# A change to a kernel

A Trainium2 kernel in Tile for eight cores. Each change is traced through the code before it is run; then its result is given, and at the end why.

## The reference

~~~python
import numpy as np
import jax
import jax.numpy as jnp
def _softmax(x, axis=-1):
    return jax.nn.softmax(x, axis=axis)
def _gelu(x):
    return jax.nn.gelu(x, approximate=True)
def _silu(x):
    return jax.nn.silu(x)
def _sigmoid(x):
    return jax.nn.sigmoid(x)
def _layernorm(x, axis=-1, eps=1e-05):
    m = jnp.mean(x, axis=axis, keepdims=True)
    v = jnp.var(x, axis=axis, keepdims=True)
    return (x - m) / jnp.sqrt(v + eps)
def _scatter_add(tgt, idx, src, axis=0):
    return tgt.at[idx].add(src)
def _segment_sum(src, seg, n):
    return jax.ops.segment_sum(src, seg, n)
kernel_name = 'mk_recurrent_d1_jaxref_r4_062429'
def setup_float32(seed: int=0):
    np.random.seed(seed)
    _w = jnp.asarray
    def _L0_attn_setup():
        import jax, jax.numpy as jnp
        import numpy as np
        DIM = 256
        NUM_HEADS = 16
        DIM_HEAD = DIM // NUM_HEADS
        NORM = DIM_HEAD ** (-0.5)
        key = jax.random.key(0)
        k0, k1, k2, k3 = jax.random.split(key, 4)
        B, N = (2, 512)
        x = jax.random.normal(k0, (B, N, DIM), dtype=jnp.float32)
        Wq = jax.random.normal(k1, (NUM_HEADS, DIM_HEAD, DIM_HEAD), dtype=jnp.float32) * DIM_HEAD ** (-0.5)
        Wp = jax.random.normal(k2, (DIM, DIM), dtype=jnp.float32) * DIM ** (-0.5)
        bp = jax.random.normal(k3, (DIM,), dtype=jnp.float32) * 0.01
        return {'x': x, 'Wq': Wq, 'Wp': Wp, 'bp': bp}
    _L0_attn_in = _L0_attn_setup()
    def _L0_ffn_setup():
        import jax, jax.numpy as jnp
        import numpy as np
        import math
        BETA = 0.9
        THRESHOLD = 1.0
        NUM_STEPS = 5
        ALPHA = 2.0
        @jax.custom_vjp
        def spike_fn(u):
            return (u > 0).astype(u.dtype)
        def _spike_fwd(u):
            return (spike_fn(u), u)
        def _spike_bwd(u, g):
            s = jnp.pi / 2.0 * ALPHA * u
            return (g * (ALPHA / 2.0) / (1.0 + s * s),)
        spike_fn.defvjp(_spike_fwd, _spike_bwd)
        key = jax.random.key(0)
        k1, k2, k3 = jax.random.split(key, 3)
        n_embd = 256
        x = jax.random.normal(k1, (4, 512, n_embd), dtype=jnp.float32)
        W_fc = jax.random.normal(k2, (4 * n_embd, n_embd), dtype=jnp.float32) / math.sqrt(n_embd)
        W_proj = jax.random.normal(k3, (n_embd, 4 * n_embd), dtype=jnp.float32) / math.sqrt(4 * n_embd)
        return {'x': x, 'W_fc': W_fc, 'W_proj': W_proj}
    _L0_ffn_in = _L0_ffn_setup()
    _d = {'L0_attn_x': _L0_attn_in['x'], 'L0_attn_Wq': _L0_attn_in['Wq'], 'L0_attn_Wp': _L0_attn_in['Wp'], 'L0_attn_bp': _L0_attn_in['bp'], 'L0_ffn_W_fc': _L0_ffn_in['W_fc'], 'L0_ffn_W_proj': _L0_ffn_in['W_proj']}
    _x0 = _d['L0_attn_x']
    _d['L0_attn_x'] = jax.random.normal(jax.random.fold_in(jax.random.key(0), 1), (16, 1024, 256), dtype=_x0.dtype)
    del _x0
    return _d
def reference_float32(L0_attn_x, L0_attn_Wq, L0_attn_Wp, L0_attn_bp, L0_ffn_W_fc, L0_ffn_W_proj):
    def _L0_attn_ref(x, Wq, Wp, bp):
        import jax, jax.numpy as jnp
        import numpy as np
        DIM = 256
        NUM_HEADS = 16
        DIM_HEAD = DIM // NUM_HEADS
        NORM = DIM_HEAD ** (-0.5)
        B, N, D = x.shape
        xh = x.reshape(B, N, NUM_HEADS, DIM_HEAD)
        q = jnp.einsum('bnhd,hed->bnhe', xh, Wq)
        scores = jnp.einsum('bnhe,bmhe->bhnm', q, q)
        scores = scores / NORM
        attn = jax.nn.softmax(scores, axis=-1)
        res = jnp.einsum('bhnm,bmhe->bnhe', attn, q)
        y = res.reshape(B, N, D)
        y = y @ Wp.T + bp
        return y
    def _L0_ffn_ref(x, W_fc, W_proj):
        import jax, jax.numpy as jnp
        import numpy as np
        import math
        BETA = 0.9
        THRESHOLD = 1.0
        NUM_STEPS = 5
        ALPHA = 2.0
        @jax.custom_vjp
        def spike_fn(u):
            return (u > 0).astype(u.dtype)
        def _spike_fwd(u):
            return (spike_fn(u), u)
        def _spike_bwd(u, g):
            s = jnp.pi / 2.0 * ALPHA * u
            return (g * (ALPHA / 2.0) / (1.0 + s * s),)
        spike_fn.defvjp(_spike_fwd, _spike_bwd)
        h = jnp.square(jax.nn.relu(jnp.einsum('bsd,fd->bsf', x, W_fc)))
        y = jnp.einsum('bsf,df->bsd', h, W_proj)
        def step(mem, _):
            reset = jax.lax.stop_gradient(spike_fn(mem - THRESHOLD))
            mem_new = BETA * mem + y - reset * THRESHOLD
            spk = spike_fn(mem_new - THRESHOLD)
            return (mem_new, spk)
        mem0 = jnp.zeros_like(y)
        _, spks = jax.lax.scan(step, mem0, None, length=NUM_STEPS)
        return jnp.sum(spks, axis=0) / NUM_STEPS
    x = L0_attn_x
    xn = _layernorm(x, axis=-1)
    s = _L0_attn_ref(xn, L0_attn_Wq, L0_attn_Wp, L0_attn_bp)
    g = _silu(_L0_ffn_ref(xn, L0_ffn_W_fc, L0_ffn_W_proj))
    x = x + s * g
    return x
_drawn_inputs = setup_float32
def setup_float32(seed=0):
    import zlib
    import numpy as np
    out = dict(_drawn_inputs(seed))
    spreads = {}
    factors = {'L0_attn_bp': 8.0}
    for name, (base, spread) in spreads.items():
        noise = np.random.default_rng([zlib.crc32(name.encode()), seed]).standard_normal(out[name].shape)
        drawn = base * np.exp(spread * noise) if base else spread * noise
        out[name] = jnp.asarray(drawn.astype(out[name].dtype))
    for name, factor in factors.items():
        out[name] = (out[name] * factor).astype(out[name].dtype)
    return out
def setup_inputs():
    return {k: jnp.asarray(v).astype(jnp.bfloat16) for k, v in setup_float32(0).items()}
def reference(**inputs):
    out = reference_float32(**{k: v.astype(jnp.float32) for k, v in inputs.items()})
    return jax.tree.map(lambda v: v.astype(jnp.bfloat16), out)
~~~

## The kernel

This version passes the check below.

~~~python
import concourse.bass as bass
from concourse import mybir
from concourse.masks import make_identity
A = mybir.ActivationFunctionType
O = mybir.AluOpType
BF = mybir.dt.bfloat16
F32 = mybir.dt.float32
I32 = mybir.dt.int32
AX = mybir.AxisListType
LIMIT = 129.0
CHUNKS = [(0, 0, 512), (0, 512, 512), (1, 0, 512), (1, 512, 256), (1, 768, 128), (1, 896, 128)]
def input_shard_spec():
    return {"L0_attn_x": (("core_a", "core_b", "hbm"), None, None)}
def kernel(tc, ins, outs):
    nc = tc.nc
    x, wq, wp, bp = ins["L0_attn_x"], ins["L0_attn_Wq"], ins["L0_attn_Wp"], ins["L0_attn_bp"]
    wfc, wpj = ins["L0_ffn_W_fc"], ins["L0_ffn_W_proj"]
    out = outs[0]
    PS = bass.MemoryType.PSUM
    with (
        nc.allow_low_precision(reason="bf16 operands of matmuls"),
        tc.tile_pool(name="one", bufs=1) as one,
        tc.tile_pool(name="work", bufs=2) as work,
        tc.tile_pool(name="big", bufs=1) as big,
        tc.tile_pool(name="rp", bufs=3) as rp,
        tc.tile_pool(name="ep", bufs=8) as ep,
        tc.tile_pool(name="ps_s", bufs=2, space=PS) as ps_s,
        tc.tile_pool(name="ps_o", bufs=1, space=PS) as ps_o,
        tc.tile_pool(name="ps_m", bufs=1, space=PS) as ps_m,
    ):
        xs = one.tile([128, 2, 8, 256], BF, name="xs")
        xv = [x[b, :, :].rearrange("(p j) d -> p j d", j=8) for b in range(2)]
        wq_s = one.tile([128, 2, 16], BF, name="wq_s")
        nc.sync.dma_start(out=xs[:, 0, 0:4, :], in_=xv[0][:, 0:4, :])
        nc.scalar.dma_start(out=wq_s[:], in_=wq[:, :, :].rearrange("(a h) e d -> (h e) a d", a=2))
        nc.sync.dma_start(out=xs[:, 0, 4:8, :], in_=xv[0][:, 4:8, :])
        wfc_s = one.tile([128, 8, 256], BF, name="wfc_s")
        wpj_s = one.tile([128, 2, 1024], BF, name="wpj_s")
        wp_s = one.tile([128, 2, 256], BF, name="wp_s")
        bp_s = one.tile([128, 256], BF, name="bp_s")
        def late_loads():
            for t in (xs[:, 1, 0, 0:1], wfc_s[:, 0, 0:1], wpj_s[:, 0, 0:1], wp_s[:, 0, 0:1]):
                nc.gpsimd.tensor_copy(out=t, in_=qt[:, 0, 0, 0:1])
            nc.sync.dma_start(out=xs[:, 1], in_=xv[1])
            nc.sync.dma_start(out=wfc_s[:], in_=wfc[:, :].rearrange("(c p) d -> p c d", p=128))
            nc.sync.dma_start(out=wpj_s[:], in_=wpj[:, :].rearrange("(c p) f -> p c f", p=128))
            nc.sync.dma_start(out=wp_s[:], in_=wp[:, :].rearrange("(c p) d -> p c d", p=128))
            nc.gpsimd.memset(bp_s[:], 0.0)
            nc.sync.dma_start(out=bp_s[0:1, :], in_=bp[:].unsqueeze(0))
        nc.scalar.preload_act_table(A.Sqrt)
        eps = one.tile([128, 1], F32, name="eps")
        nc.gpsimd.memset(eps[:], 1e-5)
        ident = one.tile([128, 128], BF, name="ident")
        make_identity(nc, ident[:])
        bmask = one.tile([128, 8, 16], BF, name="bmask")
        nc.gpsimd.memset(bmask[:], 1.0)
        nc.gpsimd.affine_select(out=bmask[:], in_=bmask[:], compare_op=O.is_ge, fill=0.0,
                                base=0, pattern=[[-16, 8], [0, 16]], channel_multiplier=1)
        nc.gpsimd.affine_select(out=bmask[:], in_=bmask[:], compare_op=O.is_ge, fill=0.0,
                                base=15, pattern=[[16, 8], [0, 16]], channel_multiplier=-1)
        wblk = one.tile([128, 4, 4, 32], BF, name="wblk")
        nc.gpsimd.memset(wblk[:], 0.0)
        sel = one.tile([128, 128], BF, name="sel")
        nc.gpsimd.memset(sel[:], 0.0)
        bias_k = one.tile([128, 1], F32, name="bias_k")
        rowmask = one.tile([128, 1], F32, name="rowmask")
        nc.gpsimd.memset(rowmask[:], 0.0)
        for j in range(4):
            nc.gpsimd.memset(sel[32 * j:32 * j + 32, 32 * j + 16:32 * j + 17], -1.0)
            nc.gpsimd.memset(bias_k[32 * j:32 * j + 32, :], 1.0)
            nc.gpsimd.memset(bias_k[32 * j:32 * j + 16, :], 0.0)
            nc.gpsimd.memset(rowmask[32 * j:32 * j + 16, :], 1.0)
        ones1 = one.tile([128, 128], BF, name="ones1")
        va = one.tile([128, 2, 8, 16, 32], BF, name="va")
        def va_pad(b):
            nc.gpsimd.memset(va[:, b, :, :, 16:32].bitcast(F32), 0.0)
            nc.gpsimd.memset(va[:, b, :, :, 16:17], 1.0)
        def late_constants():
            nc.gpsimd.memset(ones1[:], 0.0)
            nc.gpsimd.memset(ones1[0:1, :], 1.0)
            nc.gpsimd.memset(cneg[:].bitcast(F32), 0.0)
            va_pad(1)
        def soon():
            return tc.high_priority(300)
        def misc(shape, dt):
            return ps_m.tile(shape, dt, name="m", tag="m")
        wexp = one.tile([128, 2, 8, 16], BF, name="wexp")
        wv = one.tile([128, 2, 128], BF, name="wv")
        def build_wq():
            pw = misc([128, 2, 128], BF)
            for a in range(2):
                nc.gpsimd.tensor_tensor(out=wexp[:, a], in0=wq_s[:, a, :].unsqueeze(1).broadcast_to([128, 8, 16]), in1=bmask[:], op=O.mult)
                nc.tensor.transpose(pw[:, a, :], wexp[:, a].rearrange("p h d -> p (h d)"), ident[:])
            nc.scalar.copy(out=wv[:], in_=pw[:])
            for a in range(2):
                nc.gpsimd.tensor_copy(out=wblk[:, 2 * a:2 * a + 2, :, 0:16],
                                      in_=wv[:, a, :].rearrange("p (g h e) -> p g h e", g=2, h=4))
        xnt = one.tile([128, 2, 2, 1024], BF, name="xnt")
        def ln_stats(b, st, js=range(8)):
            if js[0] == 0:
                st["stats"] = work.tile([128, 8, 6], F32, name="stats")
                st["mv"] = work.tile([128, 8, 2], F32, name="mv")
            for j in js:
                nc.vector.bn_stats(out=st["stats"][:, j, :], in_=xs[:, b, j, :])
            for j in js:
                nc.vector.bn_aggr(out=st["mv"][:, j, :], in_=st["stats"][:, j, :])
        def ln_rstd(b, st):
            mv = st["mv"]
            v = work.tile([128, 8], F32, name="v")
            y = work.tile([128, 8], F32, name="rstd")
            nv = work.tile([128, 8], F32, name="nv")
            nmr = work.tile([128, 8], F32, name="nmr")
            ii = work.tile([128, 8], I32, name="ii")
            tt = work.tile([128, 8], F32, name="tt")
            nc.vector.tensor_scalar(out=v[:], in0=mv[:, :, 1], scalar1=1e-5, scalar2=None, op0=O.add)
            nc.vector.tensor_scalar(out=ii[:], in0=v[:].bitcast(I32), scalar1=1, scalar2=None, op0=O.logical_shift_right)
            nc.vector.tensor_scalar(out=y[:].bitcast(I32), in0=ii[:], scalar1=-1.0, scalar2=float(0x5F3759DF), op0=O.mult, op1=O.add)
            nc.vector.tensor_scalar(out=nv[:], in0=v[:], scalar1=-0.5, scalar2=None, op0=O.mult)
            for _ in range(3):
                nc.vector.tensor_tensor(out=tt[:], in0=y[:], in1=y[:], op=O.mult)
                nc.vector.tensor_tensor(out=tt[:], in0=tt[:], in1=nv[:], op=O.mult)
                nc.vector.scalar_tensor_tensor(out=y[:], in0=tt[:], scalar=1.5, in1=y[:], op0=O.add, op1=O.mult)
            nc.vector.scalar_tensor_tensor(out=nmr[:], in0=mv[:, :, 0], scalar=-1.0, in1=y[:], op0=O.mult, op1=O.mult)
            st["rstd"], st["nmr"] = y, nmr
            st["xn"] = big.tile([128, 8, 256], BF, name="xn")
        def ln_rstd_act(st, js):
            if js[0] == 0:
                for n in ("std", "rstd", "nmr"):
                    st[n] = work.tile([128, 8], F32, name=n)
                st["xn"] = big.tile([128, 8, 256], BF, name="xn")
            sl = slice(js[0], js[-1] + 1)
            nc.scalar.activation(st["std"][:, sl], st["mv"][:, sl, 1], A.Sqrt, bias=eps[:])
            nc.vector.reciprocal(out=st["rstd"][:, sl], in_=st["std"][:, sl])
            nc.vector.scalar_tensor_tensor(out=st["nmr"][:, sl], in0=st["mv"][:, sl, 0], scalar=-1.0, in1=st["rstd"][:, sl], op0=O.mult, op1=O.mult)
        def ln_apply(b, st, js, eng):
            for j in js:
                if eng is nc.scalar:
                    nc.scalar.activation(st["xn"][:, j, :], xs[:, b, j, :], A.Identity, scale=st["rstd"][:, j:j + 1], bias=st["nmr"][:, j:j + 1])
                else:
                    eng.tensor_scalar(out=st["xn"][:, j, :], in0=xs[:, b, j, :], scalar1=st["mv"][:, j, 0:1], scalar2=st["rstd"][:, j:j + 1],
                                      op0=O.subtract, op1=O.mult)
        def ln_transpose(b, st, a, ps, eng, js=range(8)):
            for j in js:
                nc.tensor.transpose(ps[:, j, :], st["xn"][:, j, 128 * a:128 * a + 128], ident[:])
            o, i = xnt[:, b, a, 128 * js[0]:128 * js[-1] + 128], ps[:, js[0]:js[-1] + 1, :].rearrange("p j t -> p (j t)")
            if eng is nc.scalar:
                nc.scalar.copy(out=o, in_=i)
            else:
                nc.vector.tensor_copy(out=o, in_=i)
        kt = one.tile([128, 2, 4, 1024], BF, name="kt")
        qt = one.tile([128, 2, 4, 1024], BF, name="qt")
        def proj_k(b, g, c, eng, ps=None):
            cs = slice(512 * c, 512 * c + 512)
            pk = ps if ps is not None else misc([128, 512], F32)[:]
            nc.tensor.matmul(pk, lhsT=wblk[:, g].rearrange("p h e -> p (h e)"), rhs=xnt[:, b, g // 2, cs], start=True, stop=True)
            if eng is nc.scalar:
                nc.scalar.activation(kt[:, b, g, cs], pk, A.Identity, bias=bias_k[:])
            else:
                with soon():
                    nc.vector.tensor_scalar(out=kt[:, b, g, cs], in0=pk, scalar1=bias_k[:], scalar2=None, op0=O.add)
        qmin = one.tile([128, 2, 4, 2], F32, name="qmin")
        sqs = {}
        def square(b, g, c, eng):
            sq = work.tile([128, 512], BF, name="sq")
            cs = slice(512 * c, 512 * c + 512)
            with soon():
                eng.tensor_tensor(out=sq[:], in0=kt[:, b, g, cs], in1=kt[:, b, g, cs], op=O.mult)
            sqs[b, g, c] = sq
        def proj_q(b, g, c, ps=None):
            cs = slice(512 * c, 512 * c + 512)
            pq = ps if ps is not None else misc([128, 512], F32)[:]
            nc.tensor.matmul(pq, lhsT=wblk[:, g].rearrange("p h e -> p (h e)"), rhs=xnt[:, b, g // 2, cs], start=True, stop=False)
            nc.tensor.matmul(pq, lhsT=sel[:], rhs=sqs.pop((b, g, c))[:], start=False, stop=True)
            with soon():
                nc.vector.tensor_scalar(out=qt[:, b, g, cs], in0=pq, scalar1=0.0, scalar2=None, op0=O.add, op1=O.min, accum_out=qmin[:, b, g, c:c + 1])
        flag = one.tile([1, 8], I32, name="flag")
        m128 = one.tile([128, 8], BF, name="m128")
        m1 = one.tile([1, 8], F32, name="m1")
        cmax = one.tile([128, 8, 4, 2], F32, name="cmax")
        cneg = one.tile([128, 8, 128], BF, name="cneg")
        chi = one.tile([128, 8, 4], F32, name="chi")
        checks = []
        def check(b, gs):
            s = len(checks)
            checks.append((b, gs))
            nc.vector.tensor_reduce(out=m128[:, s:s + 1], in_=qmin[:, b, gs[0]:gs[-1] + 1, :], axis=AX.XY, op=O.min)
            pm = misc([1, 128], BF)
            nc.tensor.transpose(pm[:], m128[:, s:s + 1], ident[:])
            with soon():
                nc.vector.tensor_reduce(out=m1[:, s:s + 1], in_=pm[:], axis=AX.X, op=O.min)
            nc.vector.tensor_scalar(out=flag[:, s:s + 1], in0=m1[:, s:s + 1], scalar1=-16.0 - LIMIT, scalar2=None, op0=O.is_lt)
        def true_max(s):
            b, gs = checks[s]
            for g in gs:
                for j in range(8):
                    for h in range(4):
                        for mh in range(2):
                            ps = misc([128, 512], F32)
                            rows = slice(32 * h, 32 * h + 16)
                            nc.tensor.matmul(ps[:], lhsT=qt[rows, b, g, 128 * j:128 * j + 128], rhs=kt[rows, b, g, 512 * mh:512 * mh + 512], start=True, stop=True)
                            nc.vector.tensor_reduce(out=cmax[:, j, h, mh:mh + 1], in_=ps[:], axis=AX.X, op=O.max)
                nc.vector.tensor_reduce(out=chi[:], in_=cmax[:], axis=AX.X, op=O.max)
                cv = cneg[:].rearrange("p j (h e) -> p j h e", e=32)
                nc.vector.tensor_scalar(out=cv[:, :, :, 16], in0=chi[:], scalar1=-1.0, scalar2=None, op0=O.mult)
                nc.vector.scalar_tensor_tensor(out=cv[:, :, :, 17], in0=chi[:], scalar=-1.0, in1=cv[:, :, :, 16], op0=O.mult, op1=O.subtract)
                for j in range(8):
                    pt = misc([128, 128], BF)
                    nc.tensor.transpose(pt[:], cneg[:, j, :], ident[:])
                    qs = qt[:, b, g, 128 * j:128 * j + 128]
                    nc.vector.scalar_tensor_tensor(out=qs, in0=qs, scalar=rowmask[:], in1=pt[:], op0=O.mult, op1=O.add)
        def guard(s):
            fl = flag[0:1, s:s + 1]
            unsafe = nc.values_load(fl, engines=(mybir.EngineType.PE, mybir.EngineType.DVE), min_val=0, max_val=1)
            with tc.If(unsafe, preferred_fallthrough_block=False):
                true_max(s)
        def proj_v(b, a, q, eng, ps=None):
            pv = ps if ps is not None else misc([128, 4, 128], F32)[:]
            for k in range(4):
                j = 4 * q + k
                nc.tensor.matmul(pv[:, k, :], lhsT=xnt[:, b, a, 128 * j:128 * j + 128], rhs=wv[:, a, :], start=True, stop=True)
            o, i = va[:, b, 4 * q:4 * q + 4, 8 * a:8 * a + 8, 0:16], pv.rearrange("p k (h e) -> p k h e", h=8)
            if eng is nc.scalar:
                nc.scalar.copy(out=o, in_=i)
            else:
                with soon():
                    nc.vector.tensor_copy(out=o, in_=i)
        wfct = one.tile([128, 2, 1024], BF, name="wfct")
        wpjt = one.tile([128, 8, 256], BF, name="wpjt")
        wpt = one.tile([128, 2, 256], BF, name="wpt")
        def load_wfc(a):
            pt = misc([128, 8, 128], BF)
            for c in range(8):
                nc.tensor.transpose(pt[:, c, :], wfc_s[:, c, 128 * a:128 * a + 128], ident[:])
            nc.vector.tensor_copy(out=wfct[:, a, :], in_=pt[:].rearrange("p c f -> p (c f)"))
        def load_wpj(a):
            pt = misc([128, 8, 128], BF)
            for c in range(8):
                nc.tensor.transpose(pt[:, c, :], wpj_s[:, a, 128 * c:128 * c + 128], ident[:])
            nc.vector.tensor_copy(out=wpjt[:, :, 128 * a:128 * a + 128], in_=pt[:])
        def load_wp():
            pt = misc([128, 2, 2, 128], BF)
            for a in range(2):
                for c in range(2):
                    nc.tensor.transpose(pt[:, a, c, :], wp_s[:, c, 128 * a:128 * a + 128], ident[:])
            nc.vector.tensor_copy(out=wpt[:], in_=pt[:].rearrange("p a c d -> p a (c d)"))
        gate = one.tile([128, 16, 256], BF, name="gate")
        fst = {}
        def ffn_fc(b, c, f):
            if f == 0:
                fst["h"] = work.tile([128, 8, 512], BF, name="h")
            h = fst["h"]
            ph = misc([128, 512], F32)
            for a in range(2):
                nc.tensor.matmul(ph[:], lhsT=wfct[:, a, 128 * f:128 * f + 128], rhs=xnt[:, b, a, 512 * c:512 * c + 512], start=(a == 0), stop=(a == 1))
            r = rp.tile([128, 512], F32, name="r")
            with soon():
                nc.vector.tensor_scalar(out=r[:], in0=ph[:], scalar1=0.0, scalar2=None, op0=O.max)
            nc.gpsimd.tensor_tensor(out=h[:, f, :], in0=r[:], in1=r[:], op=O.mult)
        def ffn_y(b, c, k, part):
            h = fst["h"]
            if part == 0:
                fst["py"] = misc([128, 2, 256], F32)
            py = fst["py"]
            i = part // 2
            for f in range(4 * (part % 2), 4 * (part % 2) + 4):
                nc.tensor.matmul(py[:, i, :], lhsT=h[:, f, 128 * (2 * k + i):128 * (2 * k + i) + 128], rhs=wpjt[:, f, :], start=(f == 0), stop=(f == 7))
        def ffn_y2(b, c, k):
            py = fst["py"]
            y = work.tile([128, 512], F32, name="y")
            with soon():
                nc.vector.tensor_copy(out=y[:], in_=py[:].rearrange("p a d -> p (a d)"))
            cnt = work.tile([128, 512], BF, name="cnt")
            st = {"y": y, "mem": y, "cnt": cnt}
            vq.append((lif_start, (st,)))
            for _ in range(4):
                for i in range(3):
                    vq.append((lif_step, (st, i)))
            vq.append((lif_gate, (st, b, c, k)))
            blocks.append(st)
        def lif_start(st):
            nc.vector.tensor_scalar(out=st["cnt"][:], in0=st["y"][:], scalar1=1.0, scalar2=None, op0=O.is_gt)
        def lif_step(st, i):
            y, mem, cnt = st["y"], st["mem"], st["cnt"]
            if i == 0:
                st["u"] = work.tile([128, 512], F32, name="u")
                nc.vector.scalar_tensor_tensor(out=st["u"][:], in0=mem[:], scalar=0.9, in1=y[:], op0=O.mult, op1=O.add)
            elif i == 1:
                nxt = work.tile([128, 512], F32, name="mem")
                nc.vector.scalar_tensor_tensor(out=nxt[:], in0=mem[:], scalar=1.0, in1=st["u"][:], op0=O.is_gt, op1=O.subtract, reverse1=True)
                st["mem"] = nxt
            else:
                nc.vector.scalar_tensor_tensor(out=cnt[:], in0=mem[:], scalar=1.0, in1=cnt[:], op0=O.is_gt, op1=O.add)
        def lif_gate(st, b, c, k):
            cnt = st["cnt"]
            th = work.tile([128, 512], BF, name="th")
            nc.scalar.activation(th[:], cnt[:], A.Tanh, scale=0.1)
            t0 = b * 8 + 4 * c + 2 * k
            nc.vector.scalar_tensor_tensor(out=gate[:, t0:t0 + 2, :].rearrange("p a d -> p (a d)"), in0=th[:], scalar=1.0, in1=cnt[:], op0=O.add, op1=O.mult)
            blocks.remove(st)
            gates.add((b, c, k))
        state = {}
        def finish_group(ch, gs):
            w = ch[2]
            po = state.pop("po")
            rn = state["rn"]
            normalise(ch, gs, rn, po)
            if gs[-1] == 3:
                state.pop("rn")
        def normalise(ch, gs, rn, po):
            nt, ng = ch[2] // 128, len(gs)
            pc = po
            if ch != CHUNKS[-1]:
                pc = work.tile([128, nt, 4 * ng, 17], F32, name="pc")
                with soon():
                    nc.vector.tensor_copy(out=pc[:], in_=po[:, :, :, 0:17])
            rc = work.tile([128, nt, 4 * ng], F32, name="rc")
            nc.vector.reciprocal(out=rc[:], in_=pc[:, :, :, 16])
            nc.vector.tensor_tensor(out=rn[:, :, 64 * gs[0]:64 * gs[0] + 64 * ng].rearrange("p n (h e) -> p n h e", e=16), in0=pc[:, :, :, 0:16],
                                    in1=rc[:].unsqueeze(3).broadcast_to([128, nt, 4 * ng, 16]), op=O.mult)
            if gs[-1] == 3:
                ready.append((ch, rn))
        def chunk_ready():
            if not ready:
                return False
            b, t0, w = ready[0][0]
            return all((b, t // 512, (t % 512) // 256) in gates for t in range(t0, t0 + w, 128))
        def chunk_stages(ch, rn):
            b, t0, w = ch
            nt = w // 128
            j0 = t0 // 128
            kk = min(nt, 2)
            st = {}
            out_st = []
            def turn(k):
                if k == 0:
                    st["mine"] = work.tile([128, nt, 256], BF, name="mine")
                pr = misc([128, 2, kk, 128], BF)
                for a in range(2):
                    for n in range(kk):
                        nc.tensor.transpose(pr[:, a, n, :], rn[:, k + n, 128 * a:128 * a + 128], ident[:])
                st["rt"] = rt = work.tile([128, 2, kk * 128], BF, name="rt")
                with soon():
                    nc.vector.tensor_copy(out=rt[:], in_=pr[:].rearrange("p a n t -> p a (n t)"))
            def project(k):
                rt, mine = st["rt"], st["mine"]
                py = ps_s.tile([128, kk, 256], F32, name="py", tag="s") if ch == CHUNKS[-1] else misc([128, kk, 256], F32)
                for n in range(kk):
                    nc.tensor.matmul(py[:, n, :], lhsT=ones1[:], rhs=bp_s[:], start=True, stop=False)
                    for a in range(2):
                        nc.tensor.matmul(py[:, n, :], lhsT=rt[:, a, 128 * n:128 * n + 128], rhs=wpt[:, a, :], start=False, stop=(a == 1))
                sg = work.tile([128, kk, 256], F32, name="sg")
                j = j0 + k
                with soon():
                    nc.vector.scalar_tensor_tensor(out=sg[:], in0=py[:], scalar=0.1, in1=gate[:, b * 8 + j:b * 8 + j + kk, :], op0=O.mult, op1=O.mult)
                nc.vector.tensor_tensor(out=mine[:, k:k + kk, :], in0=sg[:], in1=xs[:, b, j:j + kk, :], op=O.add)
                send(k)
            def send(k):
                mine = st["mine"][:, k:k + kk, :]
                last = ch == CHUNKS[-1]
                every = big.tile([128, 8, kk * 256], BF, name="every", tag="every")
                with tc.collective(replica_groups=[list(range(8))], shared_outs=[every[:]], sems=1) as cc:
                    (recv,) = cc.sems
                    inc = cc.remote_dma_broadcast_einops(every[:], mine.rearrange("p n d -> p (n d)"), remote_sem=recv, repeat="R p f -> S p R f")
                    cc.wait_inc(recv, inc, acquire=[every[:]])
                ov = out[:, :, :].rearrange("(r b) (p j) d -> b p r j d", b=2, j=8)[b]
                for r, eng in ((0, nc.sync), (4, nc.scalar if last else nc.sync)):
                    eng.dma_start(out=ov[:, r:r + 4, j0 + k:j0 + k + kk, :], in_=every[:, r:r + 4, :].rearrange("p r (j d) -> p r j d", d=256))
            for k in range(0, nt, kk):
                out_st += [(turn, (k,)), (project, (k,))]
            return out_st
        units = []
        for ch in CHUNKS:
            nm = 512 // ch[2]
            units += [(ch, g, m, nm, h) for g in range(4) for m in range(0, 8, nm) for h in range(4)]
        tiles, first_tile = [], {}
        while units:
            n = 3
            for u in units[:n]:
                first_tile.setdefault((u[0], u[1]), len(tiles))
            tiles.append(units[:n])
            units = units[n:]
        def scores(i):
            tl = tiles[i]
            st = ps_s.tile([128, 1536], F32, name="st", tag="s")
            with tc.high_priority(400):
                for k in range(max(u[3] for u in tl)):
                    for i, ((b, t0, w), g, m, nm, h) in enumerate(tl):
                        if k < nm:
                            o = 512 * i + w * k
                            nc.tensor.matmul(st[:, o:o + w], lhsT=kt[32 * h:32 * h + 32, b, g, 128 * (m + k):128 * (m + k) + 128],
                                             rhs=qt[32 * h:32 * h + 32, b, g, t0:t0 + w], start=True, stop=True)
            e = ep.tile([128, 1536], BF, name="e")
            n = 512 * len(tl)
            nc.scalar.activation(e[:, :n], st[:, :n], A.Exp, scale=4.0)
            return e
        def pv_matmuls(tl, e):
            for i, (ch, g, m, nm, h) in enumerate(tl):
                b, t0, w = ch
                nt = w // 128
                ng = 4 // nt
                gl = g % ng
                first = m == 0 and h == 0 and gl == 0
                if first:
                    state["po"] = ps_o.tile([128, nt, 4 * ng, 32], F32, name="po", tag="po")
                    if g == 0:
                        state["rn"] = work.tile([128, nt, 256], BF, name="rn")
                po = state["po"]
                for k in range(nm):
                    for n in range(nt):
                        o = 512 * i + w * k + 128 * n
                        nc.tensor.matmul(po[:, n, 4 * gl + h, :], lhsT=e[:, o:o + 128], rhs=va[:, b, m + k, 4 * g + h, :],
                                         start=(first and k == 0 and n == 0), stop=(m + k == 7), skip_group_check=True)
                if m + nm == 8 and h == 3 and gl == ng - 1:
                    finish_group(ch, list(range(g - ng + 1, g + 1)))
        vq, blocks, pq, ready, gates = [], [], [], [], set()
        st0, st1 = {}, {}
        build_wq()
        va_pad(0)
        pt0 = ps_s.tile([128, 8, 128], BF, name="pt0", tag="s")
        ph0 = ps_s.tile([128, 3, 512], F32, name="ph0", tag="s")
        pq1 = ps_o.tile([128, 512], F32, name="pq1", tag="po")
        for c in range(2):
            js = list(range(4 * c, 4 * c + 4))
            ln_stats(0, st0, js)
            ln_rstd_act(st0, js)
            ln_apply(0, st0, js[:3], nc.vector)
            ln_apply(0, st0, js[3:], nc.scalar)
            ln_transpose(0, st0, 0, pt0[:], nc.vector, js)
            proj_k(0, 0, c, nc.scalar, ps=ph0[:, c, :])
            square(0, 0, c, nc.vector)
            proj_q(0, 0, c, ps=ph0[:, 2, :] if c == 0 else pq1[:])
        check(0, [0])
        warm = one.tile([128, 1], F32, name="warm")
        nc.scalar.activation(warm[:], kt[:, 0, 0, 1023:1024], A.Exp, scale=0.0)
        for q in range(2):
            proj_v(0, 0, q, nc.scalar, ps=ph0[:, q, :].rearrange("p (k f) -> p k f", k=4))
        guard(0)
        late_loads()
        late_constants()
        LATE = 10**6
        bg = []
        COST = {proj_k: 1350, proj_v: 1450}
        def put(due, f, *a, cond=None, pre=None, cost=None):
            bg.append((due, cond, pre, f, a, cost or COST.get(f, 1550)))
        c0, c1, c2 = CHUNKS[:3]
        def tile_of(ch, g):
            return first_tile[ch, g]
        def put_kq(b, g, due):
            for c in range(2):
                put(due, proj_k, b, g, c, nc.vector)
            for c in range(2):
                put(due, proj_q, b, g, c, pre=(square, (b, g, c, nc.vector)))
        def put_ffn(b, c, due):
            for f in range(8):
                put(due, ffn_fc, b, c, f)
            for k in range(2):
                for part in range(4):
                    put(due, lambda k=k, part=part: [ffn_y(b, c, k, part), ffn_y2(b, c, k) if part == 3 else None],
                        cond=(lambda: len(blocks) < 2))
        guards = []
        now = {"i": -1, "free": 0}
        def put_check(due, b, gs):
            def f():
                check(b, gs)
                guards.append((min(now["i"] + 3, due), len(checks) - 1))
            put(due - 1, f)
        due = tile_of(c0, 1) - 3
        put_kq(0, 1, due - 1)
        put_check(due, 0, [1])
        due = tile_of(c0, 2) - 3
        put(due - 1, lambda: ln_transpose(0, st0, 1, misc([128, 8, 128], BF)[:], nc.vector))
        put_kq(0, 2, due - 1)
        put_check(due, 0, [2])
        for q in range(2):
            put(due + 1, proj_v, 0, 1, q, nc.vector)
        due = tile_of(c0, 3) - 3
        put_kq(0, 3, due - 1)
        put_check(due, 0, [3])
        for j in range(8):
            vq.append((ln_stats, (1, st1, [j])))
        vq.append((ln_rstd, (1, st1)))
        for js in ([0, 1, 2, 3], [4, 5, 6, 7]):
            vq.append((ln_apply, (1, st1, js, nc.vector)))
        vq.append((lambda: gates.add("ln1"), ()))
        for a in range(2):
            put(LATE, lambda a=a: ln_transpose(1, st1, a, misc([128, 8, 128], BF)[:], nc.vector), cond=lambda: "ln1" in gates)
        for f in (load_wfc, load_wpj):
            for a in range(2):
                put(LATE, f, a)
        put(LATE, load_wp)
        put_ffn(0, 0, LATE)
        due = tile_of(c2, 0) - 3
        for a in range(2):
            for q in range(2):
                put(due - 1, proj_v, 1, a, q, nc.vector)
        for g in range(4):
            put_kq(1, g, due - 1)
            put_check(due, 1, [g])
        put_ffn(0, 1, LATE)
        put_ffn(1, 0, LATE)
        put_ffn(1, 1, LATE)
        def pop_bg():
            f, a, cost = bg.pop(0)[3:]
            f(*a)
            now["free"] = max(now["free"], 1331 * now["i"]) + cost
            if bg and bg[0][2] is not None:
                bg[0][2][0](*bg[0][2][1])
        es = [scores(0), scores(1)]
        for i, tl in enumerate(tiles):
            now["i"] = i
            while guards and guards[0][0] <= i:
                guard(guards.pop(0)[1])
            if i + 2 < len(tiles):
                es.append(scores(i + 2))
            pv_matmuls(tl, es[i])
            if chunk_ready() and not pq:
                pq.extend(chunk_stages(*ready.pop(0)))
            if now["free"] < 1331 * (i + 1):
                if pq:
                    f, a = pq.pop(0)
                    f(*a)
                    now["free"] = max(now["free"], 1331 * i) + 1400
                elif bg and (bg[0][1] is None or bg[0][1]()):
                    pop_bg()
            while any(c[0] <= i + 1 for c in bg):
                pop_bg()
            for _ in range(2 if len(vq) > 14 else 1):
                if vq:
                    f, a = vq.pop(0)
                    f(*a)
        assert not bg and not vq, (len(bg), len(vq))
        while pq or ready:
            if not pq:
                pq.extend(chunk_stages(*ready.pop(0)))
            f, a = pq.pop(0)
            f(*a)
~~~

## The check

Each version is built for the chip and then run in the instruction-level simulator with its race detector on. The run must end, and the outputs must be finite and agree with the reference within bounds. A version can fail by a data race, a semaphore race, a deadlock, NaN or inf, wrong values, a read of memory that it has not written, or a refusal by the build. The simulator fills memory that was never written with NaN and refuses most reads of bytes that still belong to an earlier tile. Tile gives a tile its slot at its first write; tiles of one tag take their slots in the order in which the code first writes them, while other ready work may be reordered; a deadlock over slots is found when the kernel is built. The race detector takes semaphore waits and drains, with what follows from them, as order. Queue order serves between TensorE's matmuls and transposes, except in the row-tile case below; on another engine it does not order a compute instruction's write after an earlier compute instruction's read, whatever the distance. It also counts as data races, when nothing orders them, two engines on one PSUM bank and 32-partition quadrant, reads included; two matmuls from different row tiles of one tiling mode into one bank and quadrant; and two Pool instructions in which different Q7 cores both read or both write the same 16 partitions, the cores being counted from each operand's start partition. A wait on an engine's compute instruction covers its earlier compute instructions. Most reads of SBUF or PSUM bytes last written under another tensor's name are refused, padding included.

## Change 1, to the kernel above

~~~diff
--- before.py
+++ after.py
@@ -7,7 +7,7 @@
 F32 = mybir.dt.float32
 I32 = mybir.dt.int32
 AX = mybir.AxisListType
-LIMIT = 129.0
+LIMIT = 60.0
 CHUNKS = [(0, 0, 512), (0, 512, 512), (1, 0, 512), (1, 512, 256), (1, 768, 128), (1, 896, 128)]
 def input_shard_spec():
     return {"L0_attn_x": (("core_a", "core_b", "hbm"), None, None)}
~~~

### Trace

1. The diff has one hunk. `LIMIT = 129.0` becomes `LIMIT = 60.0`. The name is used once, in `check`, as `scalar1=-16.0 - LIMIT` with `O.is_lt`, so the threshold on `m1` moves from -145 to -76. It touches `flag`, and through `guard` the branch around `true_max`. No shape, tag, pool, bank or semaphore is altered.

2. What `m1` holds. `proj_k` adds `bias_k`, so rows 32h+16 to 32h+31 of `kt` are 1. `sel` puts -1 in column 32j+16, so row 32h+16 of `qt` is -(|q|²+16). Rows 17 to 31 are 0. `qmin` and `m1` take minima, so the flag is 1 when some |q|² in the group exceeds LIMIT. The old bound is 129, the new one 60.

3. Is the exponent still safe without the branch? The score is q_n·q_m - |q_n|² - 16, at most |q_m|²/4 - 16. At 60 that is -1, so exp's argument is at most -4. A lower limit only makes the untaken path safer. The question moves to whether the branch is now taken.

4. Size of |q|². Entries of `Wq` have variance 1/16 and a layernormed row has variance 1, so the mean is 16. The eigenvalues of WᵀW sum to about 16 and their squares to about 32, giving a deviation near 8; the largest is about 3.4. Passing 60 takes a top component near 3.7 deviations, less with help from the others: roughly 5e-4 to 1e-3 per vector. `check(0, [0])` sees 1024 tokens times 4 heads, 4096 vectors, on each of eight cores. A few per core are expected, so on some core `flag[0,0]` is 1 almost surely.

5. `guard(0)` with the branch taken, s=0, b=0, g=0. First trip j=0, h=0, mh=0: a matmul over rows 0:16 fills one bank of `misc`, and `tensor_reduce` writes `cmax[:, 0, 0, 0:1]`. The last is j=7, h=3, mh=1. Could successive row tiles collide in the bank? Tag `m` has bufs=1, so each trip's matmul waits for the earlier tile's reader on VectorE; this closes. All 64 `cmax` columns are written before `chi` is reduced.

6. The `cneg` writes. `cv[:, :, :, 16]` and `cv[:, :, :, 17]` are written: for each j, columns 16, 17, 48, 49, 80, 81, 112 and 113. That is 8 of 128 columns. Next is `nc.tensor.transpose(pt[:], cneg[:, j, :], ident[:])`, which reads all 128. Who writes the other 120?

7. The only other writer is `nc.gpsimd.memset(cneg[:].bitcast(F32), 0.0)` in `late_constants`. The call order is `guard(0)`, `late_loads()`, `late_constants()`. The memset follows the branch in the code, and the dependency on `cneg` keeps it behind the branch's accesses. At guard 0 those 120 columns were never written. `cneg` is in pool `one`, with its own slot and no earlier tenant, so the simulator holds NaN there.

8. Following the values. The transpose puts NaN in rows 0 to 15 and 18 to 31 of each 32-row block of `pt`. `qs = qs * rowmask + pt` carries it into `qt[:, 0, 0, ...]`. `scores` multiplies those rows with `kt`, so every score of heads 0 to 3, batch 0 is NaN; exp, `po`, `rc`, `rn` and the output follow.

9. Later guards. Guards 1 onward follow the memset, and columns 16 and 17 are rewritten per group. Row 16 gets -max in bf16 and row 17 the residual, both against ones in `kt`; the arithmetic holds. TensorE and VectorE alone run inside the `If`, matching `engines=`. The instructions built are unchanged apart from an immediate, so no space or slot question arises.

10. Forecast. The deciding place is the transpose of `cneg` in the first guard: 120 unwritten columns are read because its memset comes later. The lower limit makes that path run on at least one core with near certainty. Never-written bytes are filled with NaN, so the failure should show as NaN on the way, with an unwritten read as its cause. A pass would need every |q|² of group 0 below 60, which is improbable.

Verdict before the run: it produces NaN or inf (chance of passing: 5 in 100).

### Result

The version produced NaN or inf.

~~~text
concourse.bass_interp.WorkerFailure: Worker process crashed during simulation: 1 (exit code 1), 2 (exit code 1), 3 (exit code 1), 4 (exit code 1), 5 (exit code 1), 6 (exit code 1), 7 (exit code 1), 8 (exit code 1)
Worker 1 raised bass_rust.NonfiniteError: m_477 has 15360 nan elements, 93.75%
(The other workers' errors are in this exception's `raised`, and on stderr.)
~~~

## Trying a fix

Step 7 names the fault. The message's `m_477` fits a `pt` of tag `m` in `true_max`: 8 of 128 `cneg` columns are written, so transposing leaves 120 × 128 = 15360 NaN of 16384, 93.75%. The zeroing memset must precede `guard(0)`.

~~~diff
--- before.py
+++ after.py
@@ -79,5 +79,4 @@
             nc.gpsimd.memset(ones1[:], 0.0)
             nc.gpsimd.memset(ones1[0:1, :], 1.0)
-            nc.gpsimd.memset(cneg[:].bitcast(F32), 0.0)
             va_pad(1)
         def soon():
@@ -435,4 +434,5 @@
         for q in range(2):
             proj_v(0, 0, q, nc.scalar, ps=ph0[:, q, :].rearrange("p (k f) -> p k f", k=4))
+        nc.gpsimd.memset(cneg[:].bitcast(F32), 0.0)
         guard(0)
         late_loads()
~~~

All 128 columns are now zeroed before the first branch, outside it, so a taken arm transposes finite values and leaves zeros in the unused rows. Later guards rewrite only columns 16 and 17 of each block. The tile, pools and memset count stay the same. The remaining risk is a race or a numerical slip inside the rarely run arm, but its operands and tag reuse close on recount. Chance of passing: 88 in 100.

The patched version passed the check.

The run confirms that zeroing `cneg` before `guard(0)` cures the fault, with `LIMIT = 60.0` kept; the patched version was not run on a chip. The memset stays outside the branch and adds no order beyond what the arm's `cneg` accesses need. The run does not print which later guards took their branch. The printed lines show no other place to mend.

## Why change 1 failed

The deciding rule is the check's: memory never written holds NaN, and a transpose reads every column of its operand, not only those that the branch wrote. A zeroing that is issued after the first guard serves the later guards alone.

At `LIMIT = 129.0` the same lines passed, likely because `flag` kept the branch of guard 0 untaken; the fault lay latent.

On a chip (not run) the same code would add leftover SBUF bytes to `qt` through `in1=pt[:]`: rows 0 to 15 of each head alter q, and rows 18 to 31 meet ones in `kt`. The scores would be wrong unless those bytes happened to be zero, so this is harm and not only an objection of the checker.

The trace in hindsight. The forecast was right, by the real cause. Steps 6 and 7 decided it, and both hold. The -76 threshold, the bound of -1 at 60, the 4096 vectors and the 64 `cmax` columns also hold on a recount.

Step 4's tail probability was an estimate; a NaN in an `m` tile with just this share indicates that the branch ran on worker 1. All eight workers crashed, but the other errors are not printed. Step 8's path past `pt` to the output was not run, since the simulation stopped at `m_477`. The patched version passed with only the place of the memset changed, which bears the cause out.

To carry over. When a changed threshold makes a rarely taken branch run, list each buffer of which the branch reads more than it writes, and check that the rest is initialised before the branch's first read of it, whether inside the branch or ahead of the first guard, and not merely ahead of later ones.
